# A change to a kernel

A Trainium2 kernel in Tile. Each change is traced through the code before it is run; then its result is given, and at the end why.

## The inputs

From the reference program:

~~~python
kernel_name = 'mk_conv_attn_hybrid_d2_conv_nchw128_f0d9c6'
~~~

The reference program's inputs, by name, type and shape:

~~~text
x: float32 [4, 128, 64, 64]
L0_conv_Wq: float32 [64, 128]
L0_conv_sq: float32 [64]
L0_conv_bq: float32 [64]
L0_conv_Wk: float32 [64, 128]
L0_conv_sk: float32 [64]
L0_conv_bk: float32 [64]
L0_conv_Wvg: float32 [256, 128]
L0_conv_svg: float32 [256]
L0_conv_bvg: float32 [256]
L0_conv_Wp: float32 [128, 128]
L0_conv_sp: float32 [128]
L0_conv_bp: float32 [128]
L1_attn_W: float32 [128, 128]
L1_attn_b: float32 [128]
L1_ffn_W: float32 [128, 128]
L1_ffn_V: float32 [128, 128]
L1_ffn_gamma: float32 [128]
L1_ffn_beta: float32 [128]
~~~

## The kernel

This version passes the check below. Parts that the changes do not touch are left out, as marked.

~~~python
from collections import deque
from contextlib import ExitStack
from functools import partial
import concourse.bass as bass
import concourse.tile as tile
from concourse import mybir
from concourse.masks import make_identity
from concourse._compat import with_exitstack
F32 = mybir.dt.float32
I32 = mybir.dt.int32
AF = mybir.ActivationFunctionType
ALU = mybir.AluOpType
AX = mybir.AxisListType
PSUM = bass.MemoryType.PSUM
DRAM = bass.MemoryType.DRAM
P = 128
B, C, N = 4, 128, 4096
DQ = 64
SCALE = DQ ** -0.5
GROUP = 4
NT = N // P
EPS_GN, EPS_LN, EPS_BN = 1e-5, 1e-5, 1e-5
QB = 512
NB = N // QB
NQ = QB // P
PAIRS = NT // 2
LAG = 2
SHIFT = 48.0
L, W = 32, 10
G = N // L
GB = QB // L
DEN_LO, DEN_HI = 2.0**-60, 2.0**100
TOL = 2.0**-18
SQ, BQ, SK, BK, SG, BG, GAMMA, BETA = range(8)
# ... lines 35 to 43 left out
):
# ... lines 45 to 47 left out
    const = ctx.enter_context(tc.tile_pool(name="const", bufs=1))
    dram = ctx.enter_context(tc.tile_pool(name="dram", bufs=1, space=DRAM))
    wxs_d = dram.tile([B, P, L // 2, G, 2], F32, name="wxs_d")
    t_d = dram.tile([B, NB, P, 4, NQ, 32], F32, name="t_d")
    turn_d = [dram.tile([P, QB], F32, name=f"turn{i}_d") for i in range(8)]
    t2_d = dram.tile([B, C, N], F32, name="t2_d")
    wx_d = dram.tile([B, C, N], F32, name="wx_d")
    w = const.tile([P, 8 * P], F32, name="w")
    w_q, w_k, w_v, w_g, w_p, w_a, w_f, v_t = (w[:, bass.ts(i, P)] for i in range(8))
    par = const.tile([P, 8], F32, name="par")
    bpc = const.tile([P, 1], F32, name="bpc")
    bc = const.tile([P, 4, P], F32, name="bc")
    def load():
        nc.sync.dma_start(w, wts)
        nc.sync.dma_start(par, cols)
        for i in (0, 1):
            nc.sync.dma_start(bc[:, i, :], rows[i, :].partition_broadcast(P))
        nc.sync.dma_start(bpc, rows[3:4, :].rearrange("a p -> p a"))
        for i in (2, 3):
            nc.sync.dma_start(bc[:, i, :], rows[i, :].partition_broadcast(P))
    def col(i):
        return par[:, i : i + 1]
    ident = const.tile([P, P], F32, name="ident")
    make_identity(nc, ident)
    gavg = const.tile([P, P], F32, name="gavg")
# ... lines 73 to 82 left out
    quart = const.tile([P, P], F32, name="quart")
# ... lines 84 to 94 left out
    own = const.tile([P, 4], F32, name="own")
    nc.vector.tensor_reduce(own, ident.rearrange("p (a i) -> p a i", a=4), AX.X, ALU.add)
    mhalf = const.tile([P, NQ], F32, name="mhalf")
    nc.gpsimd.memset(mhalf, -0.5)
    ones = const.tile([P, 1], F32, name="ones")
    nc.gpsimd.memset(ones, 1.0)
    shift = const.tile([P, 1], F32, name="shift")
    nc.gpsimd.memset(shift, -SHIFT)
    w_vs, w_ps = w_v, w_p
    par2 = const.tile([P, 2], F32, name="par2")
    def scales():
        nc.vector.tensor_mul(w_v, w_v, bc[:, 0, :])
        nc.vector.tensor_mul(w_p, w_p, bc[:, 2, :])
        nc.vector.tensor_scalar(par2, par[:, SG : BG + 1], 0.5, None, ALU.mult)
    def shifts():
        nc.vector.tensor_scalar(bpc, bpc, -1.0, None, ALU.add)
    def inv_sqrt(dst, var, eps):
        n = dst.shape[1]
        nc.gpsimd.tensor_scalar(dst, var, eps, None, ALU.add)
        nc.gpsimd.tensor_tensor(dst, dst, mhalf[:, :n], ALU.pow)
    par_ok = const.tile([P, 4], F32, name="par_ok")
    fast(
# ... lines 117 to 121 left out
    with ExitStack() as st:
        ps = st.enter_context(tc.tile_pool(name="ps_f", bufs=1, space=PSUM))
        bad = const.tile([1, 1], I32, name="bad")
        n_ok = ps.tile([1, 1], F32, tag="f", name="n_ok")
        nc.tensor.matmul(n_ok, lhsT=par_ok[:, 0:1], rhs=ones, start=True, stop=True)
        nc.vector.tensor_scalar(bad, n_ok, P - 0.5, None, ALU.is_lt)
    again = nc.values_load(bad[0:1, 0:1], min_val=0, max_val=1, skip_runtime_bounds_check_because="a comparison gives 0 or 1")
    with tc.If(again > 0):
        general(
# ... lines 131 to 134 left out
class Work:
    def __init__(self):
        self.now = 0
        self.chains = []
    def __len__(self):
        return len(self.chains)
    def add(self, tasks, behind=1, alone=False, first=False):
        before = [c for c in self.chains if not c["alone"]]
        chain = dict(
            tasks=deque(tasks), ready=self.now + tasks[0][0], count=0, behind=behind, alone=alone,
            before=before[-1] if before and not alone and not first else None,
        )
        self.chains.insert(0 if first else len(self.chains), chain)
    def may(self, c):
        b = c["before"]
        if c["ready"] > self.now:
            return False
        if b is None or not b["tasks"]:
            return True
        return c["behind"] is not None and b["count"] > c["count"] + c["behind"]
    def step(self, c):
        task = c["tasks"].popleft()[1]
        c["count"] += 1
        if c["tasks"]:
            c["ready"] = self.now + c["tasks"][0][0]
        else:
            self.chains.remove(c)
        task()
    def run(self):
        for c in self.chains:
            if self.may(c):
                self.step(c)
                return True
        return False
    def force(self):
        self.step(self.chains[0])
# ... lines 171 to 173 left out
):
    nc = tc.nc
    keep_ctx = ExitStack()
    keep = keep_ctx.enter_context(tc.tile_pool(name="keep", bufs=1))
    bn_st = keep.tile([P, B * NB, 6], F32, name="bn_st")
    den_all = keep.tile([P, 2 * B * NT], F32, name="den_all")
    mv = keep.tile([P, 2], F32, name="bn_mv")
    gain = keep.tile([P, 1], F32, name="gain")
    bias = keep.tile([P, 1], F32, name="bias")
    first_y = keep.tile([P, 1], F32, name="first_y")
    half = keep.tile([P, 1], F32, name="half")
    nc.gpsimd.memset(half, 0.5)
    first_bias = keep.tile([P, 1], F32, name="first_bias")
    with ExitStack() as st:
        big = st.enter_context(tc.tile_pool(name="big", bufs=1))
        ep = st.enter_context(tc.tile_pool(name="ep", bufs=4))
        accp = st.enter_context(tc.tile_pool(name="accp", bufs=1))
        work = st.enter_context(tc.tile_pool(name="work", bufs=1))
        stat = st.enter_context(tc.tile_pool(name="stat", bufs=4))
        ps_o = keep_ctx.enter_context(tc.tile_pool(name="ps_o", bufs=3, space=PSUM))
        ps_m = keep_ctx.enter_context(tc.tile_pool(name="ps_m", bufs=1, space=PSUM))
        scores_ctx = ExitStack()
        ps_s = scores_ctx.enter_context(tc.tile_pool(name="ps_s", bufs=2, space=PSUM))
        ahead: deque = deque()
        pending = Work()
        def nothing():
            if ahead:
                ahead.popleft()()
        done = set()
        def flush(until=None):
            while pending and until not in done:
                pending.force()
        def attention(score_mm, bias, scale, weigh, finish, need):
            fifo: deque = deque()
            o = None
            def pop():
                nonlocal o
                n, p, e, acc = fifo.popleft()
                if p == 0:
                    o = None
                o = weigh(o, n, p, e)
                if p == PAIRS - 1:
                    finish(n, o, acc)
            for n in range(NB):
                acc = first = None
                for p in range(PAIRS):
                    need(n, p)
                    ps = ps_s.tile([P, 2, QB], F32, tag="s", name="ps")
# ... lines 222 to 224 left out
                    e = ep.tile([P, 2, QB], F32, tag="e", name="e")
                    nc.scalar.activation(e, ps, AF.Exp, scale=scale)
                    if p == 0:
                        first = e
                    elif p == 1:
                        acc = accp.tile([P, 2, QB], F32, tag="acc", name="acc", bufs=2)
                        nc.vector.tensor_tensor(acc, first, e, ALU.add)
                    else:
                        nc.vector.tensor_tensor(acc, acc, e, ALU.add)
                    fifo.append((n, p, e, acc))
                    if len(fifo) > LAG:
                        pop()
                        if p == 0:
                            pop()
                    if ahead:
                        ahead.popleft()()
                    else:
                        pending.run()
                    pending.now += 1
            while fifo:
                pop()
        def halves(lhsT, rhs):
            cols = rhs.shape[-1]
            m = ps_s.tile([P, 2, QB], F32, tag="s", name="m2")
            for r in range(2):
                rs = bass.ts(r, DQ)
                nc.tensor.matmul(m[:, r, :cols], lhsT=lhsT[rs], rhs=rhs[rs], start=True, stop=True)
            return m[:, 0, :cols], m[:, 1, :cols]
        def turn_out(blocks, dst):
            d = work.tile([P, 4, NQ, 32], F32, tag="d", name="d", bufs=2)
            turned = nc.vector.transpose(d.rearrange("q a j i -> q j a i"), blocks)
            if n_moves == 1:
                tc.keep_in_program_order(turned)
            for f in range(4):
                nc.sync.dma_start(
                    dst.rearrange("(a i) m -> i a m", a=4)[:, :, bass.ts(f, P)],
                    d[bass.ts(f, 32)].rearrange("i a j k -> i a (j k)"),
                )
        def move(blocks, dst):
            nonlocal n_moves
            via = turn_d[n_moves % len(turn_d)]
            n_moves += 1
            turn_out(blocks, via)
            nc.sync.dma_start(dst, via)
        n_moves = 0
        def layernorm(src, dst):
            mv = stat.tile([P, NQ, 2], F32, tag="mv", name="mv")
            rstd = stat.tile([P, NQ], F32, tag="rstd", name="rstd")
            sums: deque = deque()
            for j in range(NQ):
                s6 = stat.tile([P, 6], F32, tag="s6", name="s6")
                nc.vector.bn_stats(s6, src[j])
                sums.append((mv[:, j, :], s6))
                if j > 0:
                    nc.vector.bn_aggr(*sums.popleft())
            nc.vector.bn_aggr(*sums.popleft())
            inv_sqrt(rstd, mv[:, :, 1], EPS_LN)
            for j in range(NQ):
                nc.vector.tensor_scalar(
                    dst[j], src[j], mv[:, j, 0:1], rstd[:, j : j + 1],
                    ALU.subtract, ALU.mult,
                )
        def tiles(t):
            return [t[:, :, j, :] for j in range(NQ)]
        def flat(t):
            return t.rearrange("q p j i -> q (p j i)")
        def quarters(t):
            return [t[:, j, :].rearrange("q (p i) -> q p i", p=4) for j in range(NQ)]
        def both(first, second):
            def run():
                first()
                second()
            return run
        def prepare(b, bank):
            nxt = keep.tile([P, 4 * N], F32, tag="next", name="nxt")
# ... lines 300 to 302 left out
            mv = stat.tile([P, 2], F32, tag="gmv", name="gmv", bufs=2)
            dev = stat.tile([P, 3], F32, tag="gdev", name="gdev", bufs=2)
            s6 = stat.tile([P, 8, 6], F32, tag="gs6", name="gs6", bufs=1)
# ... lines 306 to 308 left out
            def stats(i):
                for j in range(2 * i, 2 * i + 2):
                    nc.vector.bn_stats(s6[:, j, :], xg[:, bass.ts(j, 512)])
            def mean():
                nc.vector.bn_aggr(mv, s6.rearrange("p a b -> p (a b)"))
                m = ps_m.tile([P, 1], F32, tag="m", name="gm")
                nc.tensor.matmul(m, lhsT=gavg, rhs=mv[:, 0:1], start=True, stop=True)
                nc.vector.tensor_copy(dev[:, 0:1], m)
                nc.vector.tensor_sub(dev[:, 1:2], mv[:, 0:1], dev[:, 0:1])
                nc.vector.scalar_tensor_tensor(
                    dev[:, 1:2], dev[:, 1:2], dev[:, 1:2], mv[:, 1:2], ALU.mult, ALU.add
                )
            def variance():
                m = ps_m.tile([P, 1], F32, tag="m", name="gv")
                nc.tensor.matmul(m, lhsT=gavg, rhs=dev[:, 1:2], start=True, stop=True)
                nc.vector.tensor_copy(dev[:, 2:3], m)
                inv_sqrt(dev[:, 2:3], dev[:, 2:3], EPS_GN)
            def normalise(i):
                xs = xg[:, bass.ts(i, N // 8)]
                normed = nc.vector.tensor_scalar(
                    xs, xs, dev[:, 0:1], dev[:, 2:3], ALU.subtract, ALU.mult
                )
                if b == 0 and i % 4 > 0:
                    tc.keep_in_program_order(normed)
            def product(ch, m):
                nc.tensor.matmul(m, lhsT=wt["qk"], rhs=xg[:, bass.ts(ch, 512)], start=True, stop=True)
            lo, hi = slice(0, DQ), slice(DQ, P)
            def queries_of(ch, m):
                cs = bass.ts(ch, 512)
                nc.vector.tensor_scalar(
                    q[lo, cs], m[lo, :], par[lo, SQ : SQ + 1], par[lo, BQ : BQ + 1],
                    ALU.mult, ALU.add,
                )
                nc.scalar.activation(
                    q[hi, cs], m[lo, :], AF.Identity, bias=par[lo, BQ : BQ + 1],
                    scale=par[lo, SQ : SQ + 1],
                )
            def keys_of(ch, m, at=slice(0, 512)):
                ks = k[lo if ch < 4 else hi, bass.ts(ch % 4, 512)]
                nc.vector.tensor_scalar(
                    ks[:, at], m[hi, at], par[hi, SK : SK + 1], par[hi, BK : BK + 1],
                    ALU.mult, ALU.add,
                )
            def queries_keys(ch):
                m = bank(False)
                product(ch, m)
                queries_of(ch, m)
                keys_of(ch, m)
# ... lines 357 to 389 left out
            def gate(ch):
                cs = bass.ts(ch, 512)
                m = bank(ch % 2 == 0)
                nc.tensor.matmul(m, lhsT=wt["g"], rhs=xg[:, cs], start=True, stop=True)
                nc.scalar.activation(
                    xg[:, cs], m, AF.Tanh, bias=par2[:, 1:2], scale=par2[:, 0:1]
                )
                nc.vector.tensor_scalar(xg[:, cs], xg[:, cs], 0.5, 0.5, ALU.mult, ALU.add)
# ... lines 398 to 411 left out
        def layer0(b, gate, q, k, v, need):
            h = big.tile([P, NT, C], F32, tag="h", name="h")
            qt = big.tile([P, N], F32, tag="qt", name="qt")
            def score_mm(n, p, half):
                r = bass.ts(half, DQ)
                return k[r, bass.ts(p, P)], q[r, bass.ts(n, QB)]
            def weigh(o, n, p, e):
                if o is None:
                    o = [ps_o.tile([P, QB], F32, tag="o", name=f"o{r}") for r in range(2)]
                for h in range(2):
                    for r in range(2):
                        rs = bass.ts(r, DQ)
                        nc.tensor.matmul(
                            o[r], lhsT=v[rs, p + h * PAIRS, :], rhs=e[rs, h, :],
                            start=(p == 0 and h == 0), stop=(p == PAIRS - 1 and h == 1),
                        )
                return o
            def finish(n, o, acc):
                cs, ts = bass.ts(n, QB), bass.ts(n, NQ)
                og = work.tile([P, QB], F32, tag="og", name="og")
                nc.scalar.copy(og, o[1])
                nc.vector.tensor_tensor(og, o[0], og, ALU.add)
                nc.vector.tensor_tensor(og, og, gate[:, cs], ALU.mult)
                rinv = stat.tile([P, NQ], F32, tag="rinv", name="rinv")
                xb = work.tile([P, QB], F32, tag="xb", name="xb")
                t = work.tile([P, 4, NQ, 32], F32, tag="t", name="t", bufs=2)
                yt = work.tile([P, 4, NQ, 32], F32, tag="h2", name="yt")
                nc.sync.dma_start(xb, x[b, :, cs])
                biased = nc.gpsimd.tensor_scalar(xb, xb, bpc, None, ALU.add)
                if b == 0 and n == 0:
                    tc.keep_in_program_order(biased)
                sub = stat.tile([P, 4, NQ], F32, tag="sub", name="sub", bufs=2)
                def sums():
                    half, blocks = acc[:, 0, :], acc[:, 1, :]
                    nc.vector.tensor_tensor(half, half, blocks, ALU.add)
                    nc.vector.transpose(blocks, half)
                    nc.vector.tensor_reduce(
                        sub, blocks.rearrange("q (f j k) -> q f j k", j=NQ, f=4), AX.X, ALU.add
                    )
                    move(xb.rearrange("c (f j k) -> c j f k", j=NQ, f=4), flat(t))
                def denominators():
                    m0, m1 = halves(quart, sub.rearrange("q f j -> q (f j)"))
                    tot = stat.tile([P, 4, NQ], F32, tag="tot", name="tot", bufs=2)
                    both = tot.rearrange("q f j -> q (f j)")
                    nc.vector.tensor_copy(both, m0)
                    nc.vector.tensor_tensor(both, both, m1, ALU.add)
                    nc.vector.tensor_tensor(
                        tot, tot,
                        own.rearrange("q (f j) -> q f j", j=1).to_broadcast([P, 4, NQ]), ALU.mult,
                    )
                    den = den_all[:, b * NT + n * NQ : b * NT + (n + 1) * NQ]
                    nc.vector.tensor_reduce(den, tot.rearrange("q f j -> q j f"), AX.X, ALU.add)
                    nc.vector.reciprocal(rinv, den)
                def projection():
                    m0, m1 = halves(wt["ps"], og)
                    nc.scalar.copy(og, m1)
                    nc.vector.tensor_tensor(og, m0, og, ALU.add)
                    move(og.rearrange("c (f j k) -> c j f k", j=NQ, f=4), flat(yt))
                def tokens():
                    for j in range(NQ):
                        nc.vector.scalar_tensor_tensor(
                            t[:, :, j, :], yt[:, :, j, :], rinv[:, j : j + 1], t[:, :, j, :],
                            ALU.mult, ALU.add,
                        )
                    nc.sync.dma_start(t_d[b, n], t)
                    layernorm(tiles(t), quarters(h[:, ts, :]))
                    move(h[:, ts, :].rearrange("q j (p i) -> q j p i", p=4), qt[:, cs])
                    hn = h[:, ts, :].rearrange("q j c -> q (j c)")
                    nc.gpsimd.tensor_scalar(hn, hn, 1.0, None, ALU.add)
                    done.add((b, n))
                pending.add([(0, sums), (4, denominators), (2, projection), (4, tokens)], behind=None)
            attention(score_mm, None, SCALE, weigh, finish, need)
            return h, qt
        def layer1(b, h, qt):
            oacc = big.tile([P, NB, QB], F32, tag="oacc", name="oacc")
            dd = big.tile([P, 2, NQ * QB], F32, tag="dd", name="dd")
            tt = big.tile([P, 3, NQ * QB], F32, tag="tt", name="tt")
# ... lines 489 to 496 left out
            def queries(n):
                cs = bass.ts(n, QB)
                m = ps_m.tile([P, QB], F32, tag="m", name="mq")
                moved = qt[:, cs].rearrange("c (p j k) -> c j p k", j=NQ, p=4)
                nc.tensor.matmul(m, lhsT=wt["a"], rhs=moved, start=True, stop=True)
                nc.scalar.copy(qt[:, cs], m)
# ... lines 503 to 520 left out
            def order(n):
                return [0, 1] if b == B - 1 and n == 0 else list(range(n, -1, -1))
            def turns(n, a):
                return a < n and not (b == B - 1 and n == 1)
            def upper(n, a):
                return a == n > 0
            STEPS = [[slice(0, 512), slice(512, 896)], [slice(0, 256), slice(256, 384)]]
            def columns(n, a, i, half, e):
                if upper(n, a):
                    j = 2 * i + half
                    return slice(j * P, QB), e.rearrange("p a b -> p (a b)")[:, STEPS[i][half]]
                return slice(0, QB), e[:, half, :]
            def packed(d, n, a):
                if upper(n, a):
                    return d[:, : 4 * 6 * 32].rearrange("q (f s j) -> q f s j", f=4, s=6)
                return d.rearrange("q (f b k j) -> q f b k j", f=4, b=NQ, k=NQ)
# ... lines 537 to 554 left out
            def send(n, a, d, t, queue, fs):
                size = (6 if upper(n, a) else 16) * 32
                for p in range(4):
                    for f in fs:
                        queue.dma_start(
                            t[bass.ts(f, 32), bass.ts(p, size)], d[bass.ts(p, 32), bass.ts(f, size)]
                        )
            def own_products():
                _, n, t, o = own_turned.popleft()
                assert any(f[0] == n for f in fifo)
                t = t[:, : 4 * 6 * 32].rearrange("q (p s k) -> q p s k", p=4, s=6)
                for j, s in ((3, 3), (2, 1), (1, 0)):
                    nc.tensor.matmul(
                        o[:, : j * P], lhsT=h[:, NQ * n + j, :],
                        rhs=t[:, :, s : s + j, :].rearrange("q p k j -> q k p j"),
                        start=False, stop=False,
                    )
            def direct():
                n, a, i, e, o = fifo.popleft()
                for half in range(2):
                    cols, es = columns(n, a, i, half, e)
                    nc.tensor.matmul(
                        o[:, cols], lhsT=h[:, NQ * a + 2 * i + half, :], rhs=es,
                        start=(a == order(n)[0] and i == 0 and half == 0),
                        stop=(a == order(n)[-1] and i == 1 and half == 1),
                    )
                if a == order(n)[-1] and i == 1:
                    part(n, o)
            def reversed_products():
                _, n, a, t = turned.popleft()
                ot = ps_o.tile([P, QB], F32, tag="o", name="ot")
                for j in range(NQ):
                    nc.tensor.matmul(
                        ot, lhsT=h[:, NQ * n + j, :],
                        rhs=t.rearrange("q (p b k j) -> q b k p j", p=4, b=NQ, k=NQ)[:, j],
                        start=(j == 0), stop=(j == NQ - 1),
                    )
                part(a, ot)
            def part(n, o):
                if n in begun:
                    nc.vector.tensor_tensor(oacc[:, n, :], oacc[:, n, :], o, ALU.add)
                else:
                    nc.vector.tensor_copy(oacc[:, n, :], o)
                begun.add(n)
                parts[n] += 1
                if parts[n] == NB - n - (b == B - 1 and n == 0):
                    finish(n)
            def finish_moved(n):
                cs = bass.ts(n, QB)
                rinv = stat.tile([P, NQ], F32, tag="rinv", name="rinv")
                t = ot = th = None
                def sums():
                    nonlocal t, ot
                    t = work.tile([P, 4, NQ, 32], F32, tag="t", name="t1", bufs=2)
                    nc.sync.dma_start(t, t_d[b, n])
                    ot = work.tile([P, 4, NQ, 32], F32, tag="og", name="otk")
                    move(oacc[:, n, :].rearrange("c (j f k) -> c j f k", j=NQ, f=4), flat(ot))
                def tokens():
                    nonlocal th
                    reciprocals(n, ot.rearrange("q p j i -> q j p i"), AX.XY, rinv)
                    for j in range(NQ):
                        nc.vector.scalar_tensor_tensor(
                            t[:, :, j, :], ot[:, :, j, :], rinv[:, j : j + 1], t[:, :, j, :],
                            ALU.mult, ALU.add,
                        )
                    h2 = work.tile([P, 4, NQ, 32], F32, tag="h2", name="h2m")
                    layernorm(tiles(t), tiles(h2))
                    th = work.tile([P, QB], F32, tag="th", name="thm")
                    move(h2.rearrange("q p j i -> q j p i"), th)
                    turn_out(t.rearrange("q p j i -> q j p i"), t2_d[b, :, cs])
                def inputs():
                    recurrence_inputs(n, th, ps_m.tile([P, QB], F32, tag="m", name="mw"))
                pending.add([(0, sums), (8, tokens), (8, inputs)])
            def reciprocals(n, o, axes, rinv):
                at = (B + b) * NT + n * NQ
                den = den_all[:, at : at + NQ]
                nc.vector.tensor_reduce(den, o, axes, ALU.add)
                nc.vector.tensor_scalar(den, den, 1.0 / C, None, ALU.mult)
                nc.vector.reciprocal(rinv, den)
            def recurrence_inputs(n, th, m):
                nc.tensor.matmul(m, lhsT=wt["f"], rhs=th, start=True, stop=True)
                nc.vector.bn_stats(bn_st[:, b * NB + n, :], m)
                m = m.rearrange("p (g i s) -> p i g s", i=L // 2, s=2)
                if b == B - 1 and n == 0:
                    last_inputs.append(m)
                elif b == B - 1:
                    nc.vector.tensor_copy(wxs[:, :, b, bass.ts(n, GB), :], m)
                else:
                    wx = work.tile([P, L // 2, GB, 2], F32, tag="wx", name="wx")
                    nc.vector.tensor_copy(wx, m)
                    nc.sync.dma_start(wxs_d[b, :, :, bass.ts(n, GB), :], wx)
            def finish(n):
                if b < B - 1 or n >= 4:
                    return finish_moved(n)
                cs = bass.ts(n, QB)
                rinv = stat.tile([P, NQ], F32, tag="rinv", name="rinv")
                t = work.tile([P, 4, NQ, 32], F32, tag="t", name="t1", bufs=2)
                if b == B - 1 and n == 0:
                    one, two = (ep.tile([P, 2, QB], F32, tag="e", name="last") for _ in range(2))
                    h2, t1 = (one[:, r, :].rearrange("q (j c) -> q j c", j=NQ) for r in range(2))
                    th = two[:, 0, :]
                    def bank():
                        return ps_o.tile([P, QB], F32, tag="o", name="ml")
                else:
                    h2 = work.tile([P, NQ, C], F32, tag="h2", name="h2")
                    th = work.tile([P, QB], F32, tag="th", name="th")
                    t1 = work.tile([P, NQ, C], F32, tag="og", name="t1b")
                    def bank():
                        return ps_m.tile([P, QB], F32, tag="m", name="m1")
                nc.sync.dma_start(t, t_d[b, n])
                def tokens():
                    m = bank().rearrange("q (j c) -> q j c", j=NQ)
                    for j in range(NQ):
                        nc.tensor.transpose(m[:, j, :], oacc[:, n, bass.ts(j, P)], ident)
                    if b == B - 1 and n == 0:
                        take_banks()
                    reciprocals(n, m, AX.X, rinv)
                    for j in range(NQ):
                        nc.vector.scalar_tensor_tensor(
                            t1[:, j, :].rearrange("q (p i) -> q p i", p=4),
                            m[:, j, :].rearrange("q (p i) -> q p i", p=4), rinv[:, j : j + 1],
                            t[:, :, j, :], ALU.mult, ALU.add,
                        )
                    layernorm(quarters(t1), quarters(h2))
                def result():
                    turn_out(t1.rearrange("q j (p i) -> q j p i", p=4), t2_d[b, :, cs])
                def turn():
                    m = bank()
                    for j in range(NQ):
                        nc.tensor.transpose(m[:, bass.ts(j, P)], h2[:, j, :], ident)
                    nc.scalar.copy(
                        th.rearrange("c (p j k) -> c j p k", j=NQ, p=4),
                        m.rearrange("c (j p k) -> c j p k", j=NQ, p=4),
                    )
                    result()
                def inputs():
                    recurrence_inputs(n, th, bank())
                if b == B - 1 and n == 0:
                    pending.add([(0, tokens)], first=True)
                    pending.add([(0, turn), (0, inputs)])
                elif b == B - 1 and n == 1:
                    pending.add([(0, tokens), (4, turn), (2, inputs)])
                elif b == B - 1 and n < 4:
                    pending.add([(0, tokens), (2, turn), (2, inputs)])
                else:
                    pending.add([(0, tokens), (8, turn), (2, inputs)])
            for n in [NB - 2, NB - 1] + list(range(NB - 3, -1, -1)):
                o = None
# ... lines 703 to 705 left out
                for a in order(n):
# ... lines 707 to 710 left out
                    for i in range(2):
                        ps = ps_s.tile([P, 2, QB], F32, tag="s", name="ps")
                        e = ep.tile([P, 2, QB], F32, tag="e", name="e")
                        if a == n == 0 and i == 1:
                            quarter(n, ps, e, before)
                        else:
                            width = 0
                            for half in range(2):
# ... lines 719 to 729 left out
                            )
                            if turns(n, a) or upper(n, a):
                                turn_tiles(n, a, i, e, packed(d, n, a))
                        if unsent:
                            unsent.popleft()()
                        before = e
                        if o is None:
                            o = ps_o.tile([P, QB], F32, tag="o", name="o")
                        if n == NB - 2 and i == 0 and a > 0:
                            queries(a - 1)
                        elif n == NB - 2 and a == 0 and i == 1:
                            flush((b, NB - 1))
                            queries(NB - 1)
                        fifo.append((n, a, i, e, o))
                        clock += 1
                        if own_turned and own_turned[0][0] <= clock:
                            own_products()
                        if len(fifo) > LAG:
                            direct()
                            if a == order(n)[0] and i == 0:
                                direct()
                        if turned and turned[0][0] <= clock:
                            reversed_products()
                        if not pending.run():
                            nothing()
                        pending.now += 2
                    if turns(n, a) or upper(n, a):
                        own = 3 if upper(n, a) else 2
                        send(n, a, d, t, nc.sync, range(own))
                        for f in range(own, NQ):
                            unsent.append(partial(send, n, a, d, t, nc.scalar, (f,)))
                    if upper(n, a):
                        own_turned.append((clock + 3, n, t, o))
                    elif turns(n, a):
                        turned.append((clock + 4, n, a, t))
            while unsent:
                unsent.popleft()()
# ... lines 767 to 770 left out
            for _ in turned:
                pending.add([(0, reversed_products)], alone=True)
        HB = B // 2
        banks = [[None] * 3 for _ in range(2)]
        last_inputs = []
        ordered = ExitStack()
        def mark(m, cols):
            nc.tensor.matmul(
                m[:, :cols], lhsT=ident, rhs=bc.rearrange("p a c -> p (a c)")[:, :cols],
                start=True, stop=True, skip_group_check=True,
            )
        def take_banks():
            scores_ctx.close()
            ps_r = keep_ctx.enter_context(tc.tile_pool(name="ps_r", bufs=1, space=PSUM))
            for i in (1, 2):
                for r in range(2):
                    banks[r][i] = ps_r.tile([P, QB], F32, tag=f"r{r}{i}", name="ps_r")
            banks[0][0] = ps_o.tile([P, QB], F32, tag="o", name="ps_r")
            banks[1][0] = ps_m.tile([P, QB], F32, tag="m", name="ps_r")
            for r in range(2):
                for i in range(3):
                    mark(banks[r][i], HB * G)
            busy(4)
        def busy(times):
            for _ in range(times):
                mark(banks[0][0], QB)
        def own_bank(_):
            return ps_m.tile([P, 512], F32, tag="m", name="mp")
        def first_bank(spare):
            return ps_o.tile([P, QB], F32, tag="o", name="po") if spare else own_bank(spare)
        parts0, norm, chunks, gates = prepare(0, first_bank)
        load()
        def warm(cols):
            m = ps_o.tile([P, QB], F32, tag="o", name="warm")
            nc.tensor.matmul(
                m[:, :cols], lhsT=ident, rhs=parts0[0][:, 1536 : 1536 + cols], start=True, stop=True
            )
# ... lines 808 to 823 left out
        def need(n, p):
            if n == 0:
                while p // 4 > 0 and n_ahead - len(ahead) < 4 * (p // 4):
                    ahead.popleft()()
        for b in range(B):
# ... lines 829 to 834 left out
            else:
                wxs = keep.tile([P, L // 2, B, G, 2], F32, tag="next", name="wxs")
# ... lines 837 to 859 left out
    with ExitStack() as st:
        scan = st.enter_context(tc.tile_pool(name="scan", bufs=1))
        t2 = scan.tile([P, B, N], F32, name="t2s")
        for b in range(B):
            nc.sync.dma_start(t2[:, b, :], t2_d[b])
        y = scan.tile([P, L // 2, B, G, 2], F32, name="y")
        state = scan.tile([P, B, G + 1], F32, name="state")
# ... lines 867 to 869 left out
        def bank(k, s):
            return banks[s][k % 3][:, : HB * G].rearrange("p (b g) -> p b g", g=G)
        def at(tile_, i, bs):
            return tile_[:, i // 2, bs, :, i % 2]
        def preload(k):
            if k < len(steps):
                for s, bs in enumerate(halves):
                    nc.vector.tensor_scalar(bank(k, s), at(wxs, steps[k], bs), gain, None, ALU.mult)
# ... lines 878 to 908 left out
        ok = scan.tile([P, 2, 2 * B * NT], F32, name="ok")
# ... lines 910 to 913 left out
        gap = scan.tile([P, B, G - 1], F32, name="gap")
# ... lines 915 to 920 left out
def general(tc, x, out, t2_d, wx_d, weights, col, par, bc, ident, gavg, inv_sqrt):
    nc = tc.nc
    w_q, w_k, w_vs, w_g, w_ps, w_a, w_f, v_t = weights
    QB = 256
    NQ = QB // P
    NB = N // QB
    KC = 1024
    NC = N // KC
    CS = 256
    LS = 128
    ctx = ExitStack()
    keep = ctx.enter_context(tc.tile_pool(name="gkeep", bufs=1))
    bn_st = keep.tile([P, B * NB, 6], F32, name="gbn_st")
    with ExitStack() as st:
        big = st.enter_context(tc.tile_pool(name="g_big", bufs=1))
        pp = st.enter_context(tc.tile_pool(name="g_pp", bufs=14))
        ptp = st.enter_context(tc.tile_pool(name="g_ptp", bufs=3))
        work = st.enter_context(tc.tile_pool(name="g_work", bufs=2))
        stat = st.enter_context(tc.tile_pool(name="g_stat", bufs=8))
        ps_s = st.enter_context(tc.tile_pool(name="g_ps_s", bufs=2, space=PSUM))
        ps_t = st.enter_context(tc.tile_pool(name="g_ps_t", bufs=2, space=PSUM))
        ps_o = st.enter_context(tc.tile_pool(name="g_ps_o", bufs=1, space=PSUM))
        ps_m = st.enter_context(tc.tile_pool(name="g_ps_m", bufs=1, space=PSUM))
        pending: deque = deque()
        def pop():
            if pending:
                pending.popleft()()
        def flush():
            while pending:
                pop()
        def attention(score_mm, scale, v, key_tile, finish):
            def scores(n, s):
                mx = stat.tile([P, NC], F32, tag="mx", name="mx")
                ls = stat.tile([P, NC], F32, tag="ls", name="ls")
                chunks = []
                for c in range(NC):
                    ps = ps_s.tile([P, 2, 512], F32, tag="s", name="ps")
# ... lines 958 to 960 left out
                    p = pp.tile([P, KC], F32, tag="p", name="p")
# ... lines 962 to 967 left out
                nmax = stat.tile([P, 1], F32, tag="nmax", name="nmax")
# ... lines 969 to 973 left out
                rinv = stat.tile([P, 1], F32, tag="rinv", name="rinv")
# ... lines 975 to 977 left out
            def weigh(o, probs, s, alone):
                pairs = [(c, j) for c in (2 * s, 2 * s + 1) for j in range(0, KC // P, 2)]
                ready: deque = deque()
                def products():
                    c, j, pt = ready.popleft()
                    for i in range(2):
                        nc.tensor.matmul(
                            o, lhsT=v[:, key_tile(c, j + i), :], rhs=pt[:, i, :],
                            start=(c == 0 and j + i == 0),
                            stop=(c == NC - 1 and j + i == KC // P - 1),
                        )
                for m, (c, j) in enumerate(pairs):
                    tp = ps_t.tile([P, 2, QB], F32, tag="t", name="tp")
# ... lines 991 to 995 left out
                    pt = ptp.tile([P, 2, QB], F32, tag="pt", name="pt")
# ... lines 997 to 1008 left out
            for n in range(NB + 1):
                now = []
                for s in range(NQ):
                    if n < NB:
                        now.append(scores(n, s))
                    if before is not None:
                        if s == 0:
                            o = ps_o.tile([P, QB], F32, tag="o", name="o")
# ... lines 1017 to 1020 left out
        def layernorm(src, dst):
            mv = stat.tile([P, NQ, 2], F32, tag="mv", name="mv")
            rstd = stat.tile([P, NQ], F32, tag="rstd", name="rstd")
            for j in range(NQ):
                s6 = stat.tile([P, 6], F32, tag="s6", name="s6")
                nc.vector.bn_stats(s6, src[:, j, :])
                nc.vector.bn_aggr(mv[:, j, :], s6)
            inv_sqrt(rstd, mv[:, :, 1], EPS_LN)
            for j in range(NQ):
                nc.vector.tensor_scalar(
                    dst[:, j, :], src[:, j, :], mv[:, j, 0:1], rstd[:, j : j + 1],
                    ALU.subtract, ALU.mult,
                )
        def group_norm(b):
            xb = big.tile([P, N], F32, tag="x", name="xb")
            for i in range(2):
                nc.sync.dma_start(xb[:, bass.ts(i, N // 2)], x[b, :, bass.ts(i, N // 2)])
            xg = big.tile([P, N], F32, tag="xg", name="xg")
            mv = stat.tile([P, 2], F32, tag="gmv", name="gmv")
            dev = stat.tile([P, 3], F32, tag="gdev", name="gdev")
            def stats():
                s6 = stat.tile([P, 8, 6], F32, tag="gs6", name="gs6", bufs=1)
                for i in range(8):
                    nc.vector.bn_stats(s6[:, i, :], xb[:, bass.ts(i, 512)])
                nc.vector.bn_aggr(mv, s6.rearrange("p a b -> p (a b)"))
            def mean():
                m = ps_m.tile([P, 1], F32, tag="m", name="gm")
                nc.tensor.matmul(m, lhsT=gavg, rhs=mv[:, 0:1], start=True, stop=True)
                nc.vector.tensor_copy(dev[:, 0:1], m)
                nc.vector.tensor_sub(dev[:, 1:2], mv[:, 0:1], dev[:, 0:1])
                nc.vector.scalar_tensor_tensor(
                    dev[:, 1:2], dev[:, 1:2], dev[:, 1:2], mv[:, 1:2], ALU.mult, ALU.add
                )
            def normalise():
                m = ps_m.tile([P, 1], F32, tag="m", name="gv")
                nc.tensor.matmul(m, lhsT=gavg, rhs=dev[:, 1:2], start=True, stop=True)
                nc.vector.tensor_copy(dev[:, 2:3], m)
                inv_sqrt(dev[:, 2:3], dev[:, 2:3], EPS_GN)
                nc.vector.tensor_scalar(
                    xg, xb, dev[:, 0:1], dev[:, 2:3], ALU.subtract, ALU.mult
                )
            return xb, xg, [stats, mean, normalise]
        def project(xg):
            q = big.tile([P, N], F32, tag="q", name="q")
            k = big.tile([P, N // 2], F32, tag="k", name="k")
            v = big.tile([P, NT, P], F32, tag="v", name="v")
            for ch in range(N // 512):
                cs = bass.ts(ch, 512)
                ps = ps_s.tile([P, 2, 512], F32, tag="s", name="pqk")
# ... lines 1070 to 1079 left out
                pv = ps_s.tile([P, 2, 512], F32, tag="s", name="pvg")
# ... lines 1081 to 1097 left out
        def layer0(xb, gate, q, k, v):
            t = big.tile([P, NT, C], F32, tag="t", name="t")
            h = big.tile([P, NT, C], F32, tag="h", name="h")
            qt = big.tile([P, N], F32, tag="qt", name="qt")
            def score_mm(i, c, half):
                r = bass.ts(half, DQ)
                return q[r, bass.ts(i, P)], k[r, bass.ts(c, 512)]
            def key_tile(c, j):
                return (c + 4 * (j // 4)) * 4 + j % 4
            def finish(n, o, rinv):
                cs, ts = bass.ts(n, QB), bass.ts(n, NQ)
                og = work.tile([P, QB], F32, tag="og", name="og")
                nc.vector.tensor_tensor(og, o, gate[:, cs], ALU.mult)
                def tokens():
                    m = ps_m.tile([P, 2 * NQ, P], F32, tag="m", name="mt")
                    for j in range(NQ):
                        nc.tensor.transpose(m[:, j, :], xb[:, bass.ts(n * NQ + j, P)], ident)
                    for j in range(NQ):
                        nc.tensor.matmul(
                            m[:, NQ + j, :], lhsT=og[:, bass.ts(j, P)], rhs=w_ps,
                            start=True, stop=True,
                        )
                    nc.vector.tensor_tensor(
                        t[:, ts, :], m[:, :NQ, :], bc[:, 3:4, :].to_broadcast([P, NQ, P]), ALU.add
                    )
                    for j in range(NQ):
                        tj = t[:, n * NQ + j, :]
                        nc.vector.scalar_tensor_tensor(
                            tj, m[:, NQ + j, :], rinv[j], tj, ALU.mult, ALU.add
                        )
                    layernorm(t[:, ts, :], h[:, ts, :])
                ht = work.tile([P, QB], F32, tag="ht", name="ht")
                def turn():
                    m = ps_m.tile([P, QB], F32, tag="m", name="mh")
                    for j in range(NQ):
                        nc.tensor.transpose(m[:, bass.ts(j, P)], h[:, n * NQ + j, :], ident)
                    nc.scalar.copy(ht, m)
                def queries():
                    m = ps_m.tile([P, QB], F32, tag="m", name="mq")
                    nc.tensor.matmul(m, lhsT=w_a, rhs=ht, start=True, stop=True)
                    nc.vector.tensor_copy(qt[:, cs], m)
                pending.extend([tokens, turn, queries])
            attention(score_mm, SCALE, v, key_tile, finish)
            return t, h, qt
        def layer1(b, t, h, qt):
            def score_mm(i, c, half):
                return qt[:, bass.ts(i, P)], qt[:, bass.ts(2 * c + half, 512)]
            def key_tile(c, j):
                return c * (KC // P) + j
            def finish(n, o, rinv):
                cs, ts = bass.ts(n, QB), bass.ts(n, NQ)
                og = work.tile([P, QB], F32, tag="og", name="oa")
                nc.vector.tensor_copy(og, o)
                h2 = work.tile([P, NQ, C], F32, tag="h2", name="h2")
                th = work.tile([P, 2, QB], F32, tag="th", name="th")
                def tokens():
                    m = ps_m.tile([P, NQ, P], F32, tag="m", name="mt")
                    for j in range(NQ):
                        nc.tensor.transpose(m[:, j, :], og[:, bass.ts(j, P)], ident)
                    for j in range(NQ):
                        tj = t[:, n * NQ + j, :]
                        nc.vector.scalar_tensor_tensor(
                            tj, m[:, j, :], rinv[j], tj, ALU.mult, ALU.add
                        )
                    layernorm(t[:, ts, :], h2)
                def turn():
                    m = ps_m.tile([P, 2, QB], F32, tag="m", name="mh")
                    for j in range(NQ):
                        nc.tensor.transpose(m[:, 0, bass.ts(j, P)], t[:, n * NQ + j, :], ident)
                        nc.tensor.transpose(m[:, 1, bass.ts(j, P)], h2[:, j, :], ident)
                    nc.scalar.copy(th, m)
                    nc.sync.dma_start(t2_d[b, :, cs], th[:, 0, :])
                def inputs():
                    m = ps_m.tile([P, QB], F32, tag="m", name="mw")
                    nc.tensor.matmul(m, lhsT=w_f, rhs=th[:, 1, :], start=True, stop=True)
                    wx = work.tile([P, QB], F32, tag="wx", name="wx")
                    nc.vector.tensor_copy(wx, m)
                    nc.vector.bn_stats(bn_st[:, b * NB + n, :], wx)
                    nc.sync.dma_start(wx_d[b, :, cs], wx)
                pending.extend([tokens, turn, inputs])
            attention(score_mm, 1.0, h, key_tile, finish)
        xb, xg, steps = group_norm(0)
# ... lines 1180 to 1190 left out
    scan = ctx.enter_context(tc.tile_pool(name="g_scan", bufs=2))
    ps_r = ctx.enter_context(tc.tile_pool(name="g_ps_r", bufs=2, space=PSUM))
    mv = keep.tile([P, 2], F32, name="gbn_mv")
    nc.vector.bn_aggr(mv, bn_st.rearrange("p a b -> p (a b)"))
    gain = keep.tile([P, 1], F32, name="ggain")
# ... lines 1196 to 1198 left out
    for ck in range(N // CS):
        cs = bass.ts(ck, CS)
        wx = scan.tile([P, B, CS], F32, tag="wx", name="wxc")
        nc.sync.dma_start(wx, wx_d[:, :, cs].rearrange("b h n -> h b n"))
        t2 = scan.tile([P, B, CS], F32, tag="t2", name="t2c")
        nc.sync.dma_start(t2, t2_d[:, :, cs].rearrange("b h n -> h b n"))
        wn = scan.tile([P, CS, B], F32, tag="wn", name="wn")
# ... lines 1206 to 1209 left out
        y = scan.tile([P, CS, B], F32, tag="y", name="y")
        for part in range(CS // LS):
            ps = ps_r.tile([P, LS, B], F32, tag="r", name="ps_r")
# ... lines 1213 to 1227 left out
def kernel(**inputs):
# ... lines 1229 to 1256 left out
    for name, a in given.items():
        a = _np.ascontiguousarray(a)
        arrays[f"in_{name}_dram"] = a
        args.append(nc.dram_tensor(f"in_{name}_dram", a.shape, _mybir.dt.from_np(a.dtype), kind="ExternalInput").ap())
    args.append(nc.dram_tensor("out_0_dram", (B, C, N), F32, kind="ExternalOutput").ap())
# ... lines 1262 to 1266 left out
~~~

## The check

Each version is built for the chip and then run in the instruction-level simulator with its race detector on. The run must end, and the outputs must be finite and agree with the reference within bounds. A version can fail by a data race, a semaphore race, a deadlock, NaN or inf, wrong values, a read of memory that it has not written, or a refusal by the build. The simulator fills memory that was never written with NaN and refuses most reads of bytes that still belong to an earlier tile. Tile gives a tile its slot at its first write; tiles of one tag take their slots in the order in which the code first writes them, while other ready work may be reordered; a deadlock over slots is found when the kernel is built.

## Change 1, to the kernel above

~~~diff
--- before.py
+++ after.py
@@ -138,7 +138,7 @@
         self.chains = []
     def __len__(self):
         return len(self.chains)
-    def add(self, tasks, behind=1, alone=False, first=False):
+    def add(self, tasks, behind=2, alone=False, first=False):
         before = [c for c in self.chains if not c["alone"]]
         chain = dict(
             tasks=deque(tasks), ready=self.now + tasks[0][0], count=0, behind=behind, alone=alone,
@@ -268,6 +268,8 @@
             nc.sync.dma_start(dst, via)
         n_moves = 0
         def layernorm(src, dst):
+            statistics(src)(dst)
+        def statistics(src):
             mv = stat.tile([P, NQ, 2], F32, tag="mv", name="mv")
             rstd = stat.tile([P, NQ], F32, tag="rstd", name="rstd")
             sums: deque = deque()
@@ -279,11 +281,13 @@
                     nc.vector.bn_aggr(*sums.popleft())
             nc.vector.bn_aggr(*sums.popleft())
             inv_sqrt(rstd, mv[:, :, 1], EPS_LN)
-            for j in range(NQ):
-                nc.vector.tensor_scalar(
-                    dst[j], src[j], mv[:, j, 0:1], rstd[:, j : j + 1],
-                    ALU.subtract, ALU.mult,
-                )
+            def scaled(dst):
+                for j in range(NQ):
+                    nc.vector.tensor_scalar(
+                        dst[j], src[j], mv[:, j, 0:1], rstd[:, j : j + 1],
+                        ALU.subtract, ALU.mult,
+                    )
+            return scaled
         def tiles(t):
             return [t[:, :, j, :] for j in range(NQ)]
         def flat(t):
@@ -602,7 +606,7 @@
             def finish_moved(n):
                 cs = bass.ts(n, QB)
                 rinv = stat.tile([P, NQ], F32, tag="rinv", name="rinv")
-                t = ot = th = None
+                t = ot = th = scaled = None
                 def sums():
                     nonlocal t, ot
                     t = work.tile([P, 4, NQ, 32], F32, tag="t", name="t1", bufs=2)
@@ -610,21 +614,24 @@
                     ot = work.tile([P, 4, NQ, 32], F32, tag="og", name="otk")
                     move(oacc[:, n, :].rearrange("c (j f k) -> c j f k", j=NQ, f=4), flat(ot))
                 def tokens():
-                    nonlocal th
+                    nonlocal scaled
                     reciprocals(n, ot.rearrange("q p j i -> q j p i"), AX.XY, rinv)
                     for j in range(NQ):
                         nc.vector.scalar_tensor_tensor(
                             t[:, :, j, :], ot[:, :, j, :], rinv[:, j : j + 1], t[:, :, j, :],
                             ALU.mult, ALU.add,
                         )
+                    scaled = statistics(tiles(t))
+                def normalised():
+                    nonlocal th
                     h2 = work.tile([P, 4, NQ, 32], F32, tag="h2", name="h2m")
-                    layernorm(tiles(t), tiles(h2))
+                    scaled(tiles(h2))
                     th = work.tile([P, QB], F32, tag="th", name="thm")
                     move(h2.rearrange("q p j i -> q j p i"), th)
                     turn_out(t.rearrange("q p j i -> q j p i"), t2_d[b, :, cs])
                 def inputs():
                     recurrence_inputs(n, th, ps_m.tile([P, QB], F32, tag="m", name="mw"))
-                pending.add([(0, sums), (8, tokens), (8, inputs)])
+                pending.add([(0, sums), (10, tokens), (3, normalised), (8, inputs)])
             def reciprocals(n, o, axes, rinv):
                 at = (B + b) * NT + n * NQ
                 den = den_all[:, at : at + NQ]
@@ -644,7 +651,7 @@
                     nc.vector.tensor_copy(wx, m)
                     nc.sync.dma_start(wxs_d[b, :, :, bass.ts(n, GB), :], wx)
             def finish(n):
-                if b < B - 1 or n >= 4:
+                if b < B - 1 or n >= 3:
                     return finish_moved(n)
                 cs = bass.ts(n, QB)
                 rinv = stat.tile([P, NQ], F32, tag="rinv", name="rinv")
@@ -759,7 +766,7 @@
                         for f in range(own, NQ):
                             unsent.append(partial(send, n, a, d, t, nc.scalar, (f,)))
                     if upper(n, a):
-                        own_turned.append((clock + 3, n, t, o))
+                        own_turned.append((clock + (4 if n > 1 else 3), n, t, o))
                     elif turns(n, a):
                         turned.append((clock + 4, n, a, t))
             while unsent:
~~~

### Trace

**Step 1. Hunks in order.**
- `Work.add`: default `behind` goes from 1 to 2. This affects every layer-1 chain that has a `before`. Layer-0 chains pass `behind=None`.
- `layernorm` becomes `statistics(src)(dst)`. It uses the same stat tags `mv`, `rstd`, `s6`.
- `finish_moved`: adds `scaled`. `tokens` is split into `tokens` and `normalised`, and the chain is `(0, sums), (10, tokens), (3, normalised), (8, inputs)`. Work tags `t` (2 bufs), `og`, `h2`, `th` (1 each) and `d` (2) are touched.
- `finish`: `n >= 3` takes the moved path, so n=3 of the last batch does too.
- `own_turned` is due at clock+4 for n>1.

**Step 2. `statistics` / `scaled`.** The closure keeps `mv`, `rstd` and `src`. `scaled` is nonlocal, set in `tokens` and called in `normalised`, and one chain runs its tasks in order. `th` is set in `normalised` before `inputs` reads it. `t` is only read between these tasks. Stat tags have 4 bufs. Another `mv` could be taken in between, but the next chain's `tokens` has count 1 and needs `b["count"] > 3`, i.e. the previous chain finished. Names and operands are sound.

**Step 3. `own_products` at clock+4.** The smallest affected row is n=2. The block a=2 ends at clock c. Then a=1 gives c+1, c+2 and a=0 gives c+3, c+4. At c+4 the fifo has just received (2,0,1) and holds three entries with n=2, so the assert holds. The call stands before `direct()`, so `stop=True` for this `o` comes later. The start matmul was popped long before. The fourth-quarter send left `unsent` at c+1, ahead of the read. Which slice of `tt` is chosen is in a left-out line. With three slices in rotation, the next send to that slice would be after c+6, and a turned tile already waits 4. This hunk closes.

**Step 4. Chain timing in layer 1, batch 0.** Rows 6,7,5,4,3,2,1,0 take 14,16,12,10,8,6,4,2 steps, 72 in all. Counting `now` from the layer's start, at step s it is 2(s-1). A row's own part ends in the first step of the next row, through the double `direct()`. Finishes: n=6 at 22 (reversed product of row 7), 7 at 31, 5 at 43, 4 at 53, 3 at 61, 2 at 67, 1 at 71. Call the chains A6, A7 and so on.
- A4: sums 53 (now 104), tokens 58 (114), normalised 60 (118, ready 117), inputs 64.
- A3: A4's count is 3 > 2, so sums 61 (120), tokens 66 (130), normalised 68 (134), inputs 72 (142).
- A2: added at 67 and needs A3's count above 2. Step 68 runs A3's normalised, so sums 69 (136), tokens ready at 146.
- A1: added at 71 and needs A2's count 3, so it does not start in layer 1.
- n=0: block (1,0) is turned at the end of row 1, due 4 clocks later, and row 0 has only two steps. It is left in `turned` and becomes `pending.add([(0, reversed_products)], alone=True)`. So `finish(0)` and chain A0 come only in the next batch's layer 0.

**Step 5. Into layer 0 of batch 1.** There `now` grows by 1 per step; L1 has now=144. Take the case most favourable to the chains, with `ahead` empty (a nonempty one only delays `pending.run()`).
- L1: reversed product, `finish(0)`, A0 added behind A1.
- L3 (146): A2 tokens. L6 (149): A2 normalised, count 3.
- L7 (150): A1 sums. L14 (157): A2 inputs. L17 (160): A1 tokens. L20 (163): A1 normalised.
- L21 (164): A0 sums, since `may` needs A1's count 3.

**Step 6. Who else takes these tags by then?** Layer-0 `finish(0)` is reached through the two pops at n=1, p=0, which is L17, before that step's `pending.run()`. It writes at once: `og = work.tile(... tag="og")`, `nc.scalar.copy(og, o[1])`. Tag `og` has one slot. So the order of first writes in `og` is A1's `otk` (L7), layer-0 `og` (L17), A0's `otk` (L21).

Did the old timing differ? With behind=1 and waits 0, 8, 8: A3 sums 61, tokens 65, inputs 69; A2 sums 67, tokens 71; A1 sums 72 (142); L5 A2 inputs; L7 A1 tokens; L8 A0 sums (151); L15 A1 inputs; L16 (159) A0 tokens. A0's `otk` was taken at L8 and last read at L16, one step before L17. The order was A0's `otk`, then `og`. The change reverses it.

**Step 7. Is the reversed order only slow, or a cycle?** A0's `otk` needs the slot that layer-0 `og` holds. That `og` is last used in `projection`: `halves(wt["ps"], og)`, the copy and add into it, then `move(og..., flat(yt))`, whose `turn_out` transposes it into a `d` tile. The layer-0 chain has `behind=None`, so all its tasks are written after A0's last. A0's `normalised` stands earlier in the code and first-writes two `d` tiles: one from `h2m`, one from `t`. Tiles of one tag are first written in code order, so the projection's `d` tile must follow `h2m`'s. But `h2m` comes from `scaled`, which needs `t` after its `scalar_tensor_tensor` with `ot`, and `ot` is the waiting `otk`.

The cycle: `otk`(A0) waits for release of `og`; `og` waits for its transpose into `d`; that `d` tile waits for the `d` tile of `h2m`; `h2m` waits for `otk`(A0). Reordering ready work does not break it, since each link is a data dependence, a release or the order within a tag.

**Step 8. Could a left-out line undo this?** Lines 767-770 and 829-834 are partly unseen; a flush of `pending` there would empty the chains. The printed `alone=True` hand-over after the layer-1 loop shows work meant to survive into the next layer, and the only printed flush is `flush((b, NB - 1))`, inside row 6 of layer 1. The length of `ahead` is unseen too, but it can only make A0 later.

**Step 9. n=3 of the last batch.** Its `t` is now taken in `sums`, at once when A4's count is 3, while n=2 takes `t` in `finish`. By the step 4 times, sums of n=3 is at 61 and finish of n=2 at 67, so the order stays. This point comes later than batch 1 anyway.

**Step 10. Weighing.** The `statistics` split and the later own products hold. The longer chains with `behind=2` push A0's `otk` from L8 to L21, past layer 0's `og` at L17, and the one-slot `og` tag then closes a cycle through `d`. It holds on every schedule, and the build would find it. The forecast is a deadlock over slots; the remaining doubt is a flush in unseen lines.

Verdict before the run: it deadlocks (chance of passing: 12 in 100).

### Result

The version deadlocked.

~~~text
DeadlockException: Deadlock detected!
Tile xb_4636 (needed by I-4639, InstDMACopy from kernel.py::443) is waiting for a slot of tag 'xb' (without tag= or offset=, a tile's tag is its name) of pool 'work' (bufs=1); all of that tag's slots are held by xb_4382.
Tile nxt_6148 (needed by I-6152, InstDMACopy from kernel.py::312) is waiting for a slot of tag 'next' of pool 'keep' (bufs=1); all of that tag's slots are held by nxt_2166.
Tile otk_4471 (needed by I-4478, InstDMACopy from kernel.py::268) is waiting for a slot of tag 'og' of pool 'work' (bufs=1); all of that tag's slots are held by og_4377.
Tile o1_4675 (needed by I-4677, InstMatmult from kernel.py::428) is waiting for a slot of tag 'o' of pool 'ps_o' (bufs=3); all of that tag's slots are held by o0_4424, o0_4674, o1_4425.
Tile e_4693 (needed by I-4694, InstActivation from kernel.py::226) is waiting for a slot of tag 'e' (without tag= or offset=, a tile's tag is its name) of pool 'ep' (bufs=4); all of that tag's slots are held by e_4621, e_4645, e_4671, e_4683.
Tile ps_4710 (needed by I-4711, InstMatmult from kernel.py::224) is waiting for a slot of tag 's' of pool 'ps_s' (bufs=2); all of that tag's slots are held by ps_4690, ps_4700.
If the tiles on a line above must be live at the same time, raise bufs= for their tag or give some of them another tag.
  line 1269, in kernel: with _tile.TileContext(nc) as tc:
~~~

## Trying a fix

Step 7 found this cycle: `otk_4471` is A0's copy, and `og_4377`, which holds the only `og` slot, is layer 0's. The waits `10`, `3`, `8` put A0's sums at L21, behind L17. They must shrink while the split and `behind=2` stay.

~~~diff
--- before.py
+++ after.py
@@ -632,5 +632,5 @@
                 def inputs():
                     recurrence_inputs(n, th, ps_m.tile([P, QB], F32, tag="m", name="mw"))
-                pending.add([(0, sums), (10, tokens), (3, normalised), (8, inputs)])
+                pending.add([(0, sums), (6, tokens), (2, normalised), (6, inputs)])
             def reciprocals(n, o, axes, rinv):
                 at = (B + b) * NT + n * NQ
~~~

Recounted, A2's sums, tokens and normalised run at 67, 70 and 71, A1's sums at 72, and A0's at L8, with its inputs at L22. Layer 0's `og` at L17 then follows `otk`, and its projection is due at L29, before L33. In the last batch chains 3, 2 and 1 end at 68, 70 and 74, before `take_banks`. The risk left is the unseen choice of `tt` slices for the later own products. Chance of passing: 80 in 100.

The patched version passed the check.

The pass confirms that with waits 6, 2 and 6 no slot cycle is left; the patched version was not run on a chip. It cures the fault and keeps the split, `behind=2`, `n >= 3` and clock+4. It gives up the longer waits: all three are shorter than the change's, and the first and last also than the original 8. As far as L17 alone goes, "They must shrink" is too strong for the last wait: by the counts, 6, 2 and 8 with `behind=2` also put A0's sums before L17 (not run). Neither that the stated projection margin at L33 nor that the bound at `take_banks` is needed was tested by the run. The forecast's bound at `take_banks` and its `tt` risk rest on left-out lines. Its L counts assume that `ahead` is empty in layer 0, and the length of `ahead` is left out too. No hunk was run alone.

## Why change 1 failed

Tiles of one tag are first written in code order, as stated under "The check". In a queue of deferred tasks that order is set by the step at which each task is called, so a wait or a `behind` decides which tile comes first in a one-slot tag.

Before the change, the waits 8 and 8 with `behind=1` put row 0's copy at L8 and its last reader at L16, ahead of layer 0's write at L17. Nothing else printed guards that order: the layer-0 chain has `behind=None`, so everything that releases its `og` is written after row 0's chain is empty.

The link through `d` stays only likely, because the message names no tile of that tag. The lines for `o`, `e`, `s` and `next` look like attention backed up behind the cycle, but `o`, `e` and `s` may also close one of their own: by the counts the projection, whose `halves` takes an `s` tile, is written after layer 0's second `finish` at L33, and that `finish` needs `og` after `otk`.

On a chip. The build stops while the instructions are being ordered, so no program exists and nothing reaches a chip.

The trace in hindsight. One intermediate count in step 6 is false: under the old timing A4's inputs are ready at step 61 and stand first in the queue, so A3's sums, tokens and inputs run at 62, 66 and 70, not 61, 65 and 69. A2's sums stay at 67, so nothing after that moves. Steps 5 to 7 decided it, and the order of the message's ids agrees with their count. Step 8's doubt about a flush in unseen lines is settled: none prevented this. Step 3 rested on the unprinted choice of the `tt` slice, and step 9 on the times of step 4. The patched version keeps both the clock+4 and row 3's moved path and passes the check, with its shorter waits.

To carry over. When a change alters waits or `behind` in a queue of deferred tasks that survives into the next layer, count the step at which each chain first writes a one-slot tag, and compare it with the next layer's first write of that tag.
